# A change to a kernel

A Trainium2 kernel in Tile for eight cores. Each change is traced through the code before it is run; then its result is given, and at the end why.

## The inputs

From the reference program:

~~~python
kernel_name = 'mk_hybrid_d1_jaxref_r8_c8e238'
~~~

The reference program's inputs, by name, type and shape, before any split over the cores:

~~~text
L0_attn_a_x: bfloat16 [4, 512, 256]
L0_attn_a_W_Q: bfloat16 [16, 256, 128]
L0_attn_a_W_K: bfloat16 [16, 256, 128]
L0_attn_a_W_V: bfloat16 [16, 256, 128]
L0_attn_a_W_O: bfloat16 [16, 128, 256]
L0_attn_a_b_Q: bfloat16 [16, 128]
L0_attn_a_b_K: bfloat16 [16, 128]
L0_attn_a_b_V: bfloat16 [16, 128]
L0_attn_a_b_O: bfloat16 [256]
L0_attn_b_Wqa: bfloat16 [256, 64]
L0_attn_b_Wqb: bfloat16 [64, 3072]
L0_attn_b_Wkva: bfloat16 [256, 128]
L0_attn_b_Wkvb: bfloat16 [64, 4096]
L0_attn_b_Wout: bfloat16 [2048, 256]
L0_ffn_conv_w: bfloat16 [256, 2]
L0_ffn_Wq: bfloat16 [256, 128]
L0_ffn_Wk: bfloat16 [256, 128]
L0_ffn_Wv: bfloat16 [256, 256]
L0_ffn_Wg: bfloat16 [256, 256]
L0_ffn_router_w: bfloat16 [16, 16, 2]
L0_ffn_Wout: bfloat16 [256, 256]
~~~

## The kernel

This version passes the check below.

~~~python
import contextlib
import numpy as np
import ml_dtypes
import concourse.bass as bass
from concourse import mybir
F32 = mybir.dt.float32
BF = mybir.dt.bfloat16
I32 = mybir.dt.int32
AF = mybir.ActivationFunctionType
ALU = mybir.AluOpType
AX = mybir.AxisListType
GROUP = [list(range(8))]
EPS = 1e-5
def input_shard_spec():
    b = ("core_a", "core_b")
    h = ("hbm", None)
    return {
        "L0_attn_a_x": (b, None, None),
        "L0_attn_a_W_Q": ("hbm", None, None),
        "L0_attn_a_W_K": ("hbm", None, None),
        "L0_attn_a_W_V": ("hbm", None, None),
        "L0_attn_a_W_O": ("hbm", None, None),
        "L0_attn_a_b_Q": h,
        "L0_attn_a_b_K": h,
        "L0_attn_a_b_V": h,
    }
def _tables():
    pos = np.arange(512, dtype=np.float64)
    th = 10000.0 ** (-2.0 * np.arange(32) / 64.0)
    ang = pos[:, None] * th[None, :]
    cos = np.repeat(np.cos(ang), 2, axis=1)
    sin = np.repeat(np.sin(ang), 2, axis=1)
    rope = np.zeros((8, 128, 2, 64), np.float32)
    for c in range(8):
        p = 8 * np.arange(64) + c
        rope[c, :64, 0] = cos[p].T
        rope[c, 64:, 0] = cos[p].T
        rope[c, :64, 1] = sin[p].T
        rope[c, 64:, 1] = sin[p].T
    mask = np.zeros((8, 128, 16), np.float32)
    for c in range(8):
        for k in range(128):
            for i in range(16):
                mask[c, k, i] = 1.0 if 8 * (k % 16) + k // 16 <= 8 * i + c else 0.0
    inv = 10000.0 ** (-np.arange(0, 8, 2) / 8.0)
    rel = np.zeros((128, 8), np.float32)
    for ch in range(128):
        f = inv[ch % 4]
        for d in range(4):
            rel[ch, d] = np.cos(d * f)
            rel[ch, 4 + d] = np.sin(d * f)
    ident = np.eye(128, dtype=np.float32)
    hs = np.zeros((128, 2, 128), np.float32)
    for q in range(128):
        for v in range(256):
            if q // 8 == v // 16:
                hs[q, v // 128, v % 128] = 1.0
    st = np.zeros((128, 2, 4, 64), np.float32)
    eb = np.zeros((64, 4, 2, 128), np.float32)
    for v in range(256):
        for t in range(4):
            st[v % 128, v // 128, t, 16 * t + v // 16] = 1.0 / 16.0
            eb[16 * t + v // 16, t, v // 128, v % 128] = 1.0
    lc = np.zeros((64, 65), np.float32)
    for p in range(64):
        for m in range(64):
            lc[p, m] = 1.0 if p % 16 == m % 16 and p // 16 <= m // 16 else 0.0
        lc[p, 64] = (p // 16 + 1) / 2.0
    return rope, mask, rel, ident, hs, st, eb, lc
def kernel(tc, ins, outs):
    nc = tc.nc
    A = lambda n: ins["L0_attn_a_" + n]
    B = lambda n: ins["L0_attn_b_" + n]
    Fi = lambda n: ins["L0_ffn_" + n]
    out = outs[0]
    rope_np, mask_np, rel_np, ident_np, hs_np, st_np, eb_np, lc_np = _tables()
    bf = lambda a: a.astype(ml_dtypes.bfloat16)
    t_rope = nc.inline_tensor(rope_np, name="t_rope")
    t_mask = nc.inline_tensor(bf(mask_np), name="t_mask")
    kp = 8 * (np.arange(128) % 16) + np.arange(128) // 16
    t_dmask = nc.inline_tensor((kp[:, None] <= kp[None, :]).astype(np.float32), name="t_dmask")
    t_rel = nc.inline_tensor(rel_np, name="t_rel")
    t_idf = nc.inline_tensor(ident_np, name="t_idf")
    t_idb = nc.inline_tensor(bf(ident_np), name="t_idb")
    t_hs = nc.inline_tensor(hs_np, name="t_hs")
    t_eb = nc.inline_tensor(eb_np, name="t_eb")
    t_lc = nc.inline_tensor(lc_np, name="t_lc")
    t_st = nc.inline_tensor(st_np, name="t_st")
    with (
        tc.sbuf_pool(name="const", bufs=1) as cp,
        tc.sbuf_pool(name="small", bufs=4) as sp,
        tc.psum_pool(name="ps", bufs=8) as pp,
    ):
        def bank(shape, dt=F32):
            return pp.tile(shape, dt, name="bank", tag="bank")
        a_stack = contextlib.ExitStack()
        ap = a_stack.enter_context(tc.sbuf_pool(name="attn", bufs=1))
        wp = a_stack.enter_context(tc.sbuf_pool(name="attn_w", bufs=2))
        x_p = ap.tile([128, 4, 256], BF, name="x_p")
        for t in range(4):
            eng = (nc.sync, nc.scalar)[t % 2]
            eng.dma_start(out=x_p[:, t], in_=A("x")[0, 128 * t:128 * t + 128].rearrange("(i c) d -> c i d", c=8))
        idf = cp.tile([128, 128], F32, name="idf")
        idb = cp.tile([128, 128], BF, name="idb")
        wq = ap.tile([128, 8, 2, 128], BF, name="wq")
        wk = ap.tile([128, 8, 2, 128], BF, name="wk")
        wv = ap.tile([128, 8, 2, 128], BF, name="wv")
        wo = ap.tile([128, 8, 256], BF, name="wo")
        nc.sync.dma_start(out=idb[:], in_=t_idb[:, :])
        def load_w(w, n, h0):
            nc.sync.dma_start(out=w[:, h0:h0 + 4], in_=A(n)[h0:h0 + 4].rearrange("h (p c) e -> p h c e", c=2))
        b8 = ap.tile([8, 3, 128], BF, name="b8")
        load_w(wq, "W_Q", 0)
        load_w(wk, "W_K", 0)
        for n, nm in enumerate(("b_Q", "b_K", "b_V")):
            nc.sync.dma_start(out=b8[:, n], in_=A(nm)[:, :])
        load_w(wv, "W_V", 0)
        dmask = ap.tile([128, 128], F32, name="dmask")
        nc.sync.dma_start(out=dmask[:], in_=t_dmask[:, :])
        load_w(wv, "W_V", 4)
        load_w(wq, "W_Q", 4)
        load_w(wk, "W_K", 4)
        nc.sync.dma_start(out=wo[:], in_=A("W_O").rearrange("h e f -> e h f"))
        bo_b = ap.tile([128, 256], BF, name="bo_b")
        nc.sync.dma_start(out=bo_b[:], in_=A("b_O")[None, :].broadcast_to((128, 256)))
        nc.sync.dma_start(out=idf[:], in_=t_idf[:, :])
        fq = cp.tile([128, 2, 128], BF, name="fq")
        fk = cp.tile([128, 2, 128], BF, name="fk")
        fks = cp.tile([128, 2, 128], BF, name="fks")
        fv = cp.tile([128, 2, 256], BF, name="fv")
        fg = cp.tile([128, 2, 256], BF, name="fg")
        for w, nm in ((fq, "Wq"), (fk, "Wk"), (fv, "Wv"), (fg, "Wg")):
            nc.sync.dma_start(out=w[:], in_=Fi(nm).rearrange("(p c) e -> p c e", c=2))
        fo = cp.tile([128, 2, 256], BF, name="fo")
        nc.sync.dma_start(out=fo[:], in_=Fi("Wout").rearrange("(c p) f -> p c f", p=128))
        cwb = cp.tile([128, 2, 2], BF, name="cwb")
        nc.sync.dma_start(out=cwb[:], in_=Fi("conv_w").rearrange("(p c) k -> p c k", c=2))
        rwb = cp.tile([128, 256, 2], BF, name="rwb")
        nc.sync.dma_start(
            out=rwb[:].rearrange("p v k -> p (v k)"),
            in_=Fi("router_w").rearrange("h v k -> (h v k)")[None, :].broadcast_to((128, 512)),
        )
        rel = cp.tile([128, 8], F32, name="rel")
        nc.sync.dma_start(out=rel[:], in_=t_rel[:, :])
        hs = cp.tile([128, 2, 128], F32, name="hs")
        nc.sync.dma_start(out=hs[:], in_=t_hs[:, :, :])
        st = cp.tile([128, 2, 4, 64], F32, name="st")
        nc.sync.dma_start(out=st[:], in_=t_st[:, :, :, :])
        eb = cp.tile([64, 4, 2, 128], F32, name="eb")
        nc.sync.dma_start(out=eb[:], in_=t_eb[:, :, :, :])
        lc = cp.tile([64, 65], F32, name="lc")
        nc.sync.dma_start(out=lc[:], in_=t_lc[:, :])
        wqa = cp.tile([128, 2, 64], BF, name="wqa")
        nc.sync.dma_start(out=wqa[:], in_=B("Wqa").rearrange("(p c) r -> p c r", c=2))
        wkva = cp.tile([128, 2, 128], BF, name="wkva")
        nc.sync.dma_start(out=wkva[:], in_=B("Wkva").rearrange("(p c) r -> p c r", c=2))
        wqb = cp.tile([64, 16, 192], BF, name="wqb")
        nc.sync.dma_start(out=wqb[:], in_=B("Wqb").rearrange("r (h e) -> r h e", h=16))
        wkvb = cp.tile([64, 16, 256], BF, name="wkvb")
        nc.sync.dma_start(out=wkvb[:], in_=B("Wkvb").rearrange("r (h e) -> r h e", h=16))
        wob = cp.tile([128, 16, 256], BF, name="wob")
        nc.sync.dma_start(out=wob[:], in_=B("Wout").rearrange("(h e) f -> e h f", h=16))
        pid = nc.sync.partition_id()
        rope = cp.tile([128, 2, 64], F32, name="rope")
        nc.sync.dma_start(out=rope[:], in_=t_rope[bass.ds(pid, 1)].rearrange("o p k i -> (o p) k i"))
        cosb = cp.tile([128, 64], BF, name="cosb")
        nc.gpsimd.tensor_copy(cosb[:], rope[:, 0])
        mask = cp.tile([128, 16], BF, name="mask")
        nc.sync.dma_start(out=mask[:], in_=t_mask[bass.ds(pid, 1)].rearrange("o p i -> (o p) i"))
        mhalf = cp.tile([128, 2], F32, name="mhalf")
        nc.gpsimd.memset(mhalf[:], -0.5)
        warm = cp.tile([1, 1], F32, name="warm")
        nc.gpsimd.memset(warm[:], 0.0)
        nc.scalar.activation(warm[:], warm[:], AF.Exp)
        def rsqrt(dst, src, shape, iters=2):
            ib = sp.tile(shape, I32, name="rs_i", tag="rs_i%d" % shape[1])
            t = sp.tile(shape, F32, name="rs_t", tag="rs_t%d" % shape[1])
            nc.vector.tensor_scalar(ib[:], src.bitcast(I32), 1, None, ALU.logical_shift_right)
            nc.vector.tensor_scalar(ib[:], ib[:], -1.0, float(0x5F3759DF), ALU.mult, ALU.add)
            y = ib[:].bitcast(F32)
            for it in range(iters):
                o = dst if it == iters - 1 else y
                nc.vector.tensor_tensor(t[:], y, y, ALU.mult)
                nc.vector.scalar_tensor_tensor(t[:], t[:], -0.5, src, ALU.mult, ALU.mult)
                nc.vector.scalar_tensor_tensor(o, t[:], 1.5, y, ALU.add, ALU.mult)
        def layernorm(x3, xn3, P, n):
            s6 = sp.tile([P, n, 6], F32, name="s6", tag="s6")
            mv = sp.tile([P, n, 2], F32, name="mv", tag="mv")
            rs = sp.tile([P, n], F32, name="rs", tag="rs")
            ve = sp.tile([P, n], F32, name="ve", tag="ve")
            for t in range(n):
                nc.vector.bn_stats(s6[:, t], x3[:, t])
                nc.vector.bn_aggr(mv[:, t], s6[:, t])
                if t % 2:
                    nc.gpsimd.tensor_scalar(ve[:, t - 1:t + 1], mv[:, t - 1:t + 1, 1], EPS, None, ALU.add)
                    nc.gpsimd.tensor_tensor(rs[:, t - 1:t + 1], ve[:, t - 1:t + 1], mhalf[:P], ALU.pow)
            for t in range(n):
                nc.vector.tensor_scalar(xn3[:, t], x3[:, t], mv[:, t, 0:1], rs[:, t:t + 1], ALU.subtract, ALU.mult)
        xnf = ap.tile([128, 4, 256], F32, name="xnf", tag="xnf")
        layernorm(x_p[:], xnf[:], 128, 4)
        xnh = ap.tile([128, 4, 256], BF, name="xnh")
        xnl = ap.tile([128, 4, 256], BF, name="xnl")
        xh = ap.tile([128, 2, 512], BF, name="xh")
        xl = ap.tile([128, 2, 512], BF, name="xl")
        for t in range(4):
            nc.scalar.copy(xnh[:, t], xnf[:, t])
            (nc.vector, nc.gpsimd)[t % 2].tensor_tensor(xnl[:, t], xnf[:, t], xnh[:, t], ALU.subtract)
        for src, dst, eng in ((xnh, xh, nc.scalar.copy), (xnl, xl, nc.vector.tensor_copy)):
            ps = bank([128, 2, 512], BF)
            for t in range(4):
                for c in range(2):
                    nc.tensor.transpose(ps[:, c, 128 * t:128 * t + 128], src[:, t, c::2], idb[:])
            eng(dst[:], ps[:])
        xs = (xh, xl)
        bT = cp.tile([128, 3, 8], F32, name="bT")
        psb = bank([128, 3, 8], BF)
        for n in range(3):
            nc.tensor.transpose(psb[:, n], b8[:, n], idb[:8, :8])
        nc.vector.tensor_copy(bT[:], psb[:])
        bvT = ap.tile([128, 8], BF, name="bvT")
        nc.vector.tensor_copy(bvT[:], psb[:, 2])
        vh = ap.tile([128, 4, 8, 129], BF, name="vh")
        vl = ap.tile([128, 4, 8, 129], BF, name="vl")
        nc.gpsimd.memset(vl[:, :, :, 128:129], 0.0)
        nc.gpsimd.memset(vh[:, :, :, 128:129], 1.0)
        def proj_qk(h):
            qh, ql, kh, kl = (wp.tile([128, 512], BF, name=nm) for nm in ("qh", "ql", "kh", "kl"))
            for w, n, hi, lo in ((wq, 0, qh, ql), (wk, 1, kh, kl)):
                ps = bank([128, 512])
                k = 0
                for c in range(2):
                    for xx in xs:
                        nc.tensor.matmul(ps[:], lhsT=w[:, h, c], rhs=xx[:, c], start=(k == 0), stop=(k == 3))
                        k += 1
                nc.scalar.activation(hi[:], ps[:], AF.Identity, bias=bT[:, n, h:h + 1])
                nc.vector.scalar_tensor_tensor(lo[:], ps[:], bT[:, n, h:h + 1], hi[:], ALU.add, ALU.subtract)
            return qh, ql, kh, kl
        def proj_v(g, t):
            ps = bank([128, 4, 128])
            k = 0
            for c in range(2):
                for xx in xs:
                    nc.tensor.matmul(ps[:], lhsT=xx[:, c, 128 * t:128 * t + 128], rhs=wv[:, 4 * g:4 * g + 4, c], start=(k == 0), stop=(k == 3))
                    k += 1
            nc.scalar.copy(vh[:, t, 4 * g:4 * g + 4, 0:128], ps[:])
            nc.vector.tensor_tensor(vl[:, t, 4 * g:4 * g + 4, 0:128], ps[:], vh[:, t, 4 * g:4 * g + 4, 0:128], ALU.subtract)
        zh = ap.tile([128, 8, 4, 128], BF, name="zh")
        zl = ap.tile([128, 8, 4, 128], BF, name="zl")
        SC = 1.0 / float(np.sqrt(128.0))
        spans = [[(0, 0, 1), (1, 1, 1), (2, 2, 1), (3, 3, 1)], [(0, 1, 3), (2, 3, 1)], [(1, 2, 2)]]
        blk = {}
        for grp in spans:
            for (j, q0, nq) in grp:
                for q in range(nq):
                    blk[(j, q0 + q)] = len(blk)
        def scores(qh, ql, kh, kl):
            pf = wp.tile([128, 10, 128], F32, name="pf")
            ph = wp.tile([128, 10, 128], BF, name="ph")
            pl = wp.tile([128, 10, 128], BF, name="pl")
            at = 0
            for grp in spans:
                n0 = at
                ps = bank([128, 512])
                for (j, q0, nq) in grp:
                    o = (at - n0) * 128
                    k = 0
                    for kk, qq in ((kh, qh), (kh, ql), (kl, qh)):
                        nc.tensor.matmul(
                            ps[:, o:o + 128 * nq], lhsT=kk[:, 128 * j:128 * j + 128],
                            rhs=qq[:, 128 * q0:128 * (q0 + nq)], start=(k == 0), stop=(k == 2),
                        )
                        k += 1
                    at += nq
                nc.scalar.activation(pf[:, n0:at].rearrange("p a b -> p (a b)"), ps[:, 0:128 * (at - n0)], AF.Exp, scale=SC)
                if n0 == 0:
                    nc.gpsimd.tensor_tensor(pf[:, 0:4], pf[:, 0:4], dmask[:].unsqueeze(1).broadcast_to((128, 4, 128)), ALU.mult)
                nc.vector.tensor_copy(ph[:, n0:at], pf[:, n0:at])
                nc.gpsimd.tensor_tensor(pl[:, n0:at], pf[:, n0:at], ph[:, n0:at], ALU.subtract)
            return ph, pl
        def weighted(h, ph, pl):
            rc = sp.tile([128, 4], F32, name="rc")
            zn = wp.tile([128, 4, 128], F32, name="zn")
            znh = wp.tile([128, 4, 128], BF, name="znh")
            znl = wp.tile([128, 4, 128], BF, name="znl")
            for half in range(2):
                pz = bank([128, 2, 129])
                for qq in range(2):
                    q = 2 * half + qq
                    seq = []
                    for j in range(q + 1):
                        b = blk[(j, q)]
                        seq += [(ph, vh, b, j), (ph, vl, b, j), (pl, vh, b, j)]
                    for n, (p, v, b, j) in enumerate(seq):
                        nc.tensor.matmul(pz[:, qq], lhsT=p[:, b], rhs=v[:, j, h], start=(n == 0), stop=(n == len(seq) - 1))
                r2 = slice(2 * half, 2 * half + 2)
                nc.vector.reciprocal(rc[:, r2], pz[:, :, 128])
                nc.vector.tensor_tensor(zn[:, r2], pz[:, :, 0:128], rc[:, r2].unsqueeze(2).broadcast_to((128, 2, 128)), ALU.mult)
            nc.vector.tensor_copy(znh[:], zn[:])
            nc.gpsimd.tensor_tensor(znl[:], zn[:], znh[:], ALU.subtract)
            return znh, znl
        def transp(h, znh, znl):
            pt = bank([128, 2, 4, 128], BF)
            for n, z in enumerate((znh, znl)):
                for q in range(4):
                    nc.tensor.transpose(pt[:, n, q], z[:, q], idb[:])
            nc.scalar.copy(zh[:, h], pt[:, 0])
            nc.vector.tensor_copy(zl[:, h], pt[:, 1])
        xr = ap.tile([128, 4, 256], F32, name="xr")
        bo2 = ap.tile([128, 256], F32, name="bo2")
        def bias_rows():
            ps = bank([128, 256])
            for h in range(8):
                nc.tensor.matmul(ps[:], lhsT=bvT[:, h:h + 1].broadcast_to((128, 128)), rhs=wo[:, h], start=(h == 0), stop=(h == 7))
            nc.vector.scalar_tensor_tensor(bo2[:], bo_b[:], 0.5, ps[:], ALU.mult, ALU.add)
            for t in range(4):
                nc.vector.scalar_tensor_tensor(xr[:, t], x_p[:, t], 0.5, bo2[:], ALU.mult, ALU.add)
        po = [None] * 4
        def outproj(heads):
            for q in range(4):
                if po[q] is None:
                    po[q] = bank([128, 256])
                for h in heads:
                    for zz in (zh, zl):
                        nc.tensor.matmul(po[q][:], lhsT=zz[:, h, q], rhs=wo[:, h], start=(h == 0 and zz is zh), stop=(h == 7 and zz is zl))
        cw = cp.tile([128, 2, 2], F32, name="cw")
        rd = cp.tile([128, 256], F32, name="rd")
        wr = cp.tile([128, 2, 16], F32, name="wr")
        wvc = cp.tile([128, 2, 256], F32, name="wvc")
        vm = cp.tile([128, 2, 16], F32, name="vm")
        wvh = cp.tile([128, 2, 256], BF, name="wvh")
        wvl = cp.tile([128, 2, 256], BF, name="wvl")
        wrh = cp.tile([128, 2, 16, 8], BF, name="wrh")
        wrl = cp.tile([128, 2, 16, 8], BF, name="wrl")
        wth = cp.tile([128, 2, 4, 64], BF, name="wth")
        wtl = cp.tile([128, 2, 4, 64], BF, name="wtl")
        fof = cp.tile([128, 2, 256], F32, name="fof")
        lcb = cp.tile([64, 64], BF, name="lcb")
        nc.gpsimd.memset(wth[:], 0.0)
        nc.gpsimd.memset(wtl[:], 0.0)
        def ffn_prep():
            ks_src = fk[:].rearrange("p c (h two f) -> p c h two f", two=2, f=4)
            ks_dst = fks[:].rearrange("p c (h two f) -> p c h two f", two=2, f=4)
            for c in range(2):
                nc.gpsimd.tensor_copy(ks_dst[:, c, :, 0], ks_src[:, c, :, 1])
                nc.gpsimd.tensor_scalar(ks_dst[:, c, :, 1], ks_src[:, c, :, 0], -1.0, None, ALU.mult)
            nc.vector.tensor_copy(cw[:], cwb[:])
            nc.vector.tensor_copy(lcb[:], lc[:, 0:64])
            nc.scalar.copy(fof[:], fo[:])
            nc.vector.tensor_tensor(rd[:], rwb[:, :, 0], rwb[:, :, 1], ALU.subtract)
            for c in range(2):
                tmp = wvc[:, c]
                nc.vector.tensor_tensor(tmp, fv[:, c], rd[:], ALU.mult)
                nc.vector.tensor_reduce(wr[:, c], tmp.rearrange("p (h v) -> p h v", v=16), AX.X, ALU.add)
                nc.vector.tensor_reduce(vm[:, c], fv[:, c].rearrange("p (h v) -> p h v", v=16), AX.X, ALU.add)
                nc.vector.scalar_tensor_tensor(
                    wvc[:, c].rearrange("p (h v) -> p h v", v=16),
                    vm[:, c].unsqueeze(2).broadcast_to((128, 16, 16)), -1.0 / 16.0,
                    fv[:, c].rearrange("p (h v) -> p h v", v=16), ALU.mult, ALU.add,
                )
            nc.vector.tensor_copy(wvh[:], wvc[:])
            nc.gpsimd.tensor_tensor(wvl[:], wvc[:], wvh[:], ALU.subtract)
            for c in range(2):
                wb = wr[:, c].unsqueeze(2).broadcast_to((128, 16, 8))
                nc.vector.tensor_copy(wrh[:, c], wb)
                nc.vector.tensor_tensor(wrl[:, c], wb, wrh[:, c], ALU.subtract)
                for t in range(4):
                    nc.vector.tensor_copy(wth[:, c, t, 16 * t:16 * t + 16], wrh[:, c, :, 0])
                    nc.vector.tensor_copy(wtl[:, c, t, 16 * t:16 * t + 16], wrl[:, c, :, 0])
        qk = {0: proj_qk(0)}
        P, Z = {}, {}
        for it in range(10):
            if it < 8:
                P[it] = scores(*qk.pop(it))
            if it < 7:
                qk[it + 1] = proj_qk(it + 1)
            if it == 0:
                for t in range(4):
                    proj_v(0, t)
            elif it < 5:
                proj_v(1, it - 1)
            elif it == 5:
                bias_rows()
                ffn_prep()
            if 1 <= it < 9:
                Z[it - 1] = weighted(it - 1, *P.pop(it - 1))
            if it == 9:
                outproj(range(7))
            if it >= 2:
                transp(it - 2, *Z.pop(it - 2))
        outproj([7])
        snd = ap.tile([128, 4, 256], F32, name="snd", tag="xnf")
        for q in range(4):
            nc.vector.tensor_tensor(snd[:, q], po[q][:], xr[:, q], ALU.add)
        rcv = cp.tile([64, 8, 256], F32, name="rcv")
        with tc.collective(replica_groups=GROUP, shared_outs=[rcv[:]], sems=1) as cc:
            (sem,) = cc.sems
            inc = cc.remote_dma_broadcast_einops(rcv[:], snd[:], remote_sem=sem, rearrange="R (S p) q f -> S (q p) R f")
            cc.wait_inc(sem, inc, acquire=[rcv[:]])
        x1 = cp.tile([128, 2, 256], F32, name="x1")
        rv = rcv[:].rearrange("p (a b k) f -> p a b k f", a=2, b=2)
        nc.vector.tensor_tensor(x1[0:64, 0], rv[:, 0, 0, 0], rv[:, 0, 0, 1], ALU.add)
        nc.vector.tensor_tensor(x1[64:128, 0], rv[:, 0, 1, 0], rv[:, 0, 1, 1], ALU.add)
        nc.gpsimd.tensor_tensor(x1[64:128, 1], rv[:, 1, 1, 0], rv[:, 1, 1, 1], ALU.add)
        nc.vector.tensor_tensor(x1[0:64, 1], rv[:, 1, 0, 0], rv[:, 1, 0, 1], ALU.add)
        a_stack.close()
        b_stack = contextlib.ExitStack()
        bp = b_stack.enter_context(tc.sbuf_pool(name="late", bufs=1))
        fp = b_stack.enter_context(tc.sbuf_pool(name="ffn_w", bufs=1))
        wp = b_stack.enter_context(tc.sbuf_pool(name="late_w", bufs=2))
        wqT = cp.tile([128, 16, 64], BF, name="wqT")
        wkT = cp.tile([128, 16, 2, 64], BF, name="wkT")
        for g in range(2):
            ps = bank([128, 8, 64], BF)
            for h in range(8):
                nc.tensor.transpose(ps[:, h], wqb[:, 8 * g + h, 0:128], idb[:64, :64])
            nc.any.tensor_copy(wqT[:, 8 * g:8 * g + 8], ps[:])
        for g in range(4):
            ps = bank([128, 4, 2, 64], BF)
            for h in range(4):
                for s in range(2):
                    nc.tensor.transpose(ps[:, h, s], wkvb[:, 4 * g + h, 128 * s:128 * s + 128], idb[:64, :64])
            nc.any.tensor_copy(wkT[:, 4 * g:4 * g + 4], ps[:])
        wqn = cp.tile([64, 8, 2, 64], BF, name="wqn")
        for g in range(2):
            ps = bank([64, 8, 64])
            for h in range(8):
                nc.tensor.matmul(ps[:, h], lhsT=wqT[:, 8 * g + h], rhs=wkT[:, 8 * g + h, 0], start=True, stop=True)
            nc.any.tensor_copy(wqn[:, 4 * g:4 * g + 4].rearrange("p a b c -> p (a b) c"), ps[:])
        vo = cp.tile([128, 8, 256], BF, name="vo")
        for g in range(4):
            ps = bank([128, 2, 256])
            for m in range(2):
                for par in range(2):
                    h = 2 * (2 * g + m) + par
                    nc.tensor.matmul(ps[64 * par:64 * par + 64, m], lhsT=wkT[:, h, 1], rhs=wob[:, h], start=True, stop=True)
            nc.any.tensor_copy(vo[:, 2 * g:2 * g + 2], ps[:])
        wqp = cp.tile([64, 8, 2, 64], BF, name="wqp")
        wqs = cp.tile([64, 8, 2, 64], BF, name="wqs")
        wq4 = wqb[:].rearrange("p (a b) e -> p a b e", b=2)
        for par in range(2):
            src = wq4[:, :, par, 128:192]
            s2 = src.rearrange("p a (j two) -> p a j two", two=2)
            d2 = wqs[:, :, 1 - par].rearrange("p a (j two) -> p a j two", two=2)
            nc.gpsimd.tensor_copy(wqp[:, :, 1 - par], src)
            nc.gpsimd.tensor_scalar(d2[:, :, :, 0], s2[:, :, :, 1], -1.0, None, ALU.mult)
            nc.gpsimd.tensor_copy(d2[:, :, :, 1], s2[:, :, :, 0])
        wks = cp.tile([128, 2, 64], BF, name="wks")
        s2 = wkva[:, :, 64:128].rearrange("p c (j two) -> p c j two", two=2)
        d2 = wks[:].rearrange("p c (j two) -> p c j two", two=2)
        nc.gpsimd.tensor_scalar(d2[:, :, :, 0], s2[:, :, :, 1], -1.0, None, ALU.mult)
        nc.gpsimd.tensor_copy(d2[:, :, :, 1], s2[:, :, :, 0])
        def ffn(xin, xout, last):
            xn = fp.tile([128, 2, 256], F32, name="f_xn")
            layernorm(xin[:], xn[:], 128, 2)
            a = fp.tile([128, 2, 256], F32, name="f_a")
            u = fp.tile([128, 2, 256], F32, name="f_u")
            hf = fp.tile([128, 2, 256], F32, name="f_hf")
            hh = fp.tile([128, 2, 256], BF, name="f_hh")
            hl = fp.tile([128, 2, 256], BF, name="f_hl")
            for c in range(2):
                pt = bank([128, 256])
                for t in range(2):
                    nc.tensor.transpose(pt[:, 128 * t:128 * t + 128], xn[:, t, c::2], idf[:])
                nc.scalar.activation(a[:, c], pt[:], AF.Identity, scale=cw[:, c, 1:2])
                nc.vector.scalar_tensor_tensor(a[:, c, 64:256], pt[:, 0:192], cw[:, c, 0:1], a[:, c, 64:256], ALU.mult, ALU.add)
                nc.scalar.activation(u[:, c], a[:, c], AF.Tanh, scale=0.5)
                nc.vector.scalar_tensor_tensor(hf[:, c], u[:, c], 1.0, a[:, c], ALU.add, ALU.mult)
                nc.scalar.copy(hh[:, c], hf[:, c])
                nc.vector.tensor_tensor(hl[:, c], hf[:, c], hh[:, c], ALU.subtract)
            def proj(dst, w_hi, w_lo=None, lo=True):
                prods = [(w_hi, hh)] + ([(w_hi, hl)] if lo else []) + ([(w_lo, hh)] if w_lo is not None else [])
                k, end = 0, 2 * len(prods) - 1
                for c in range(2):
                    for w, x in prods:
                        nc.tensor.matmul(dst, lhsT=w(c), rhs=x[:, c], start=(k == 0), stop=(k == end))
                        k += 1
            pqk = bank([128, 2, 256])
            proj(pqk[:, 0], lambda c: fq[:, c])
            proj(pqk[:, 1], lambda c: fk[:, c])
            pks = bank([128, 2, 256])
            proj(pks[:, 0], lambda c: fks[:, c])
            proj(pks[:, 1], lambda c: wrh[:, c].rearrange("p h r -> p (h r)"), lambda c: wrl[:, c].rearrange("p h r -> p (h r)"))
            pd = bank([64, 2, 64])
            k = 0
            for t in range(4):
                for c in range(2):
                    for w, x in ((wth, hh), (wth, hl), (wtl, hh)):
                        nc.tensor.matmul(pd[:, 0], lhsT=w[:, c, t], rhs=x[:, c, 64 * t:64 * t + 64], start=(k == 0), stop=(k == 23))
                        k += 1
            pv = bank([128, 2, 256])
            for m in range(2):
                proj(pv[:, m], lambda c: wvh[:, c, 128 * m:128 * m + 128], lambda c: wvl[:, c, 128 * m:128 * m + 128])
            pg = bank([128, 2, 256])
            for m in range(2):
                proj(pg[:, m], lambda c: fg[:, c, 128 * m:128 * m + 128], lo=not last)
            uq = fp.tile([128, 256], F32, name="f_uq")
            q4 = fp.tile([128, 256], F32, name="f_q4")
            nc.scalar.activation(uq[:], pqk[:, 0], AF.Tanh, scale=0.25)
            nc.vector.scalar_tensor_tensor(q4[:], uq[:], 1.0, pqk[:, 0], ALU.add, ALU.mult)
            off = (0, 256, 448, 576)
            pr = fp.tile([128, 640], F32, name="f_pr")
            pa = [bank([128, 448]), bank([128, 448])]
            pb = bank([128, 2, 192])
            nc.vector.tensor_tensor(pr[:, 0:256], q4[:], pqk[:, 1], ALU.mult)
            for c in range(2):
                nc.tensor.matmul(pa[c][:, 0:256], lhsT=hs[:, c], rhs=pr[:, 0:256], start=True, stop=True)
            sg = fp.tile([128, 256], BF, name="f_sg")
            nc.vector.tensor_scalar(sg[:], pks[:, 1], 0.0, -0.5, ALU.is_ge, ALU.add)
            kds, sss = [], []
            for d in (1, 2, 3):
                w = 64 * (4 - d)
                kd = fp.tile([128, w], F32, name="f_kd%d" % d)
                ss = fp.tile([128, w], BF, name="f_ss%d" % d)
                nc.scalar.activation(kd[:], pqk[:, 1, 0:w], AF.Identity, scale=rel[:, d:d + 1])
                nc.gpsimd.tensor_tensor(ss[:], sg[:, 0:w], sg[:, 64 * d:256], ALU.mult)
                kds.append(kd)
                sss.append(ss)
            for d in (1, 2, 3):
                w = 64 * (4 - d)
                kd, ss = kds[d - 1], sss[d - 1]
                nc.vector.scalar_tensor_tensor(kd[:], pks[:, 0, 0:w], rel[:, 4 + d:5 + d], kd[:], ALU.mult, ALU.add)
                nc.vector.scalar_tensor_tensor(kd[:], ss[:], 0.0, kd[:], ALU.is_gt, ALU.mult)
                nc.vector.tensor_tensor(pr[:, off[d]:off[d] + w], q4[:, 64 * d:256], kd[:], ALU.mult)
                for c in range(2):
                    if d == 1:
                        nc.tensor.matmul(pa[c][:, 256:448], lhsT=hs[:, c], rhs=pr[:, 256:448], start=True, stop=True)
                    if d == 3:
                        nc.tensor.matmul(pb[:, c], lhsT=hs[:, c], rhs=pr[:, 448:640], start=True, stop=True)
            vs = fp.tile([128, 2, 256], F32, name="f_vs")
            nc.scalar.copy(vs[:], pv[:])
            ob = fp.tile([128, 2, 256], F32, name="f_ob")
            tm = fp.tile([128, 2, 384], F32, name="f_tm")
            for c in range(2):
                nc.vector.tensor_tensor(ob[:, c], pa[c][:, 0:256], vs[:, c], ALU.mult)
            for c in range(2):
                nc.vector.tensor_tensor(tm[:, c, 0:192], pa[c][:, 256:448], vs[:, c, 0:192], ALU.mult)
            nc.vector.tensor_tensor(ob[:, :, 64:256], ob[:, :, 64:256], tm[:, :, 0:192], ALU.add)
            nc.vector.tensor_tensor(tm[:, :, 192:320], pb[:, :, 0:128], vs[:, :, 0:128], ALU.mult)
            nc.vector.tensor_tensor(tm[:, :, 320:384], pb[:, :, 128:192], vs[:, :, 0:64], ALU.mult)
            nc.vector.tensor_tensor(ob[:, :, 128:256], ob[:, :, 128:256], tm[:, :, 192:320], ALU.add)
            nc.vector.tensor_tensor(ob[:, :, 192:256], ob[:, :, 192:256], tm[:, :, 320:384], ALU.add)
            sq = fp.tile([128, 2, 256], F32, name="f_sq")
            for c in range(2):
                nc.scalar.activation(sq[:, c], ob[:, c], AF.Square)
            rows = [sp.tile([64, 64], F32, name="f_w%d" % n) for n in range(4)]
            ab, s2, cnt, w0 = rows
            sb = sp.tile([64, 64], BF, name="f_sb")
            nc.vector.tensor_scalar(sb[:], pd[:, 0], 0.0, -0.5, ALU.is_ge, ALU.add)
            nc.tensor.matmul(pd[:, 1], lhsT=lcb[:], rhs=sb[:], start=True, stop=True)
            nc.scalar.activation(ab[:], pd[:, 0], AF.Abs)
            nc.scalar.activation(ab[:], ab[:], AF.Exp, scale=-0.5)
            nc.vector.tensor_scalar(s2[:], ab[:], 1.0, None, ALU.add)
            nc.vector.scalar_tensor_tensor(cnt[:], pd[:, 1], 2.0, sb[:], ALU.mult, ALU.mult)
            nc.vector.scalar_tensor_tensor(cnt[:], cnt[:], lc[:, 64:65], s2[:], ALU.add, ALU.mult)
            nc.vector.scalar_tensor_tensor(w0[:], cnt[:], 2048.0 * EPS, cnt[:], ALU.mult, ALU.mult)
            ug = fp.tile([128, 2, 256], F32, name="f_ug")
            nc.scalar.activation(ug[:], pg[:], AF.Tanh, scale=0.25)
            nc.vector.scalar_tensor_tensor(ug[:], ug[:], 1.0, pg[:], ALU.add, ALU.mult)
            og = fp.tile([128, 2, 256], F32, name="f_og")
            nc.gpsimd.tensor_tensor(og[:], ob[:], ug[:], ALU.mult)
            pw = bank([64, 64])
            for c in range(2):
                for t in range(4):
                    nc.tensor.matmul(pw[:], lhsT=st[:, c, t], rhs=sq[:, c, 64 * t:64 * t + 64], start=(c == 0 and t == 0), stop=(c == 1 and t == 3))
            wv_ = sp.tile([64, 64], F32, name="f_wv")
            nc.vector.tensor_tensor(wv_[:], pw[:], w0[:], ALU.add)
            rs = sp.tile([64, 64], F32, name="f_rs")
            rsqrt(rs[:], wv_[:], [64, 64])
            pbc = bank([128, 2, 256])
            yf = fp.tile([128, 2, 256], BF if last else F32, name="f_yf%d" % last)
            for c in range(2):
                for t in range(4):
                    nc.tensor.matmul(pbc[:, c, 64 * t:64 * t + 64], lhsT=eb[:, t, c], rhs=rs[:], start=True, stop=True)
                nc.vector.tensor_tensor(yf[:, c], og[:, c], pbc[:, c], ALU.mult)
            wout = fo if last else fof
            for t in range(2):
                po = bank([128, 256])
                for c in range(2):
                    nc.tensor.matmul(po[:], lhsT=yf[:, c, 128 * t:128 * t + 128], rhs=wout[:, c], start=(c == 0), stop=(c == 1))
                nc.vector.scalar_tensor_tensor(xout[:, t], po[:], 0.25, xin[:, t], ALU.mult, ALU.add)
        x2 = cp.tile([128, 2, 256], F32, name="x2")
        ffn(x1, x2, 0)
        xn = wp.tile([128, 2, 256], BF, name="b_xn")
        layernorm(x2[:], xn[:], 128, 2)
        pt = bank([128, 2, 2, 128], BF)
        for t in range(2):
            for c in range(2):
                nc.tensor.transpose(pt[:, c, t], xn[:, t, c::2], idb[:])
        xT = bp.tile([128, 2, 256], BF, name="b_xT")
        nc.vector.tensor_copy(xT[:], pt[:].rearrange("p c t i -> p c (t i)"))
        pk = bank([128, 256])
        pk2 = bank([128, 256])
        pq = bank([64, 256])
        for c in range(2):
            nc.tensor.matmul(pk[:], lhsT=wkva[:, c], rhs=xT[:, c], start=(c == 0), stop=(c == 1))
        for c in range(2):
            nc.tensor.matmul(pk2[64:128], lhsT=wks[:, c], rhs=xT[:, c], start=(c == 0), stop=(c == 1))
        for c in range(2):
            nc.tensor.matmul(pq[:], lhsT=wqa[:, c], rhs=xT[:, c], start=(c == 0), stop=(c == 1))
        kown = cp.tile([128, 4, 64], BF, name="kown")
        nc.scalar.copy(kown[0:64], pk[0:64].rearrange("p (t i) -> p t i", t=4))
        kt1 = wp.tile([128, 4, 64], F32, name="kt1")
        kt2 = wp.tile([128, 4, 64], F32, name="kt2")
        rb = lambda s, k, n: rope[s, k].unsqueeze(1).broadcast_to((s.stop - s.start, n, 64))
        hi64 = slice(64, 128)
        nc.vector.tensor_tensor(kt1[hi64], pk[hi64].rearrange("p (t i) -> p t i", t=4), rb(hi64, 0, 4), ALU.mult)
        nc.vector.tensor_tensor(kt2[hi64], pk2[hi64].rearrange("p (t i) -> p t i", t=4), rb(hi64, 1, 4), ALU.mult)
        nc.vector.tensor_tensor(kown[hi64], kt1[hi64], kt2[hi64], ALU.add)
        k1 = cp.tile([128, 8, 4, 64], BF, name="k1")
        with tc.collective(replica_groups=GROUP, shared_outs=[k1[:]], sems=1) as cc:
            (sem,) = cc.sems
            inc = cc.remote_dma_broadcast_einops(k1[:], kown[:], remote_sem=sem, repeat="R p t i -> S p R t i")
            cc.wait_inc(sem, inc, acquire=[k1[:]])
        qa = bp.tile([64, 256], BF, name="qa")
        nc.scalar.copy(qa[:], pq[:])
        qE = bp.tile([128, 16, 8, 16], BF, name="qE")
        qO = bp.tile([128, 16, 8, 16], BF, name="qO")
        for g in range(4):
            pn = bank([128, 2, 256])
            pp1 = bank([128, 2, 256])
            pp2 = bank([128, 2, 256])
            for m in range(2):
                a = 2 * g + m
                for dst, w in ((pp1, wqp), (pp2, wqs), (pn, wqn)):
                    nc.tensor.matmul(dst[:, m], lhsT=w[:, a].rearrange("p b c -> p (b c)"), rhs=qa[:], start=True, stop=True)
            def perm(ap):
                return ap.rearrange("p m (b i) -> p b m i", i=16)
            aa = slice(2 * g, 2 * g + 2)
            t0 = wp.tile([128, 8, 64], BF, name="q_t0")
            t1 = wp.tile([128, 8, 64], BF, name="q_t1")
            t2 = wp.tile([128, 8, 64], BF, name="q_t2")
            nc.scalar.copy(t0[:], pp1[:].rearrange("p m (t i) -> p (m t) i", i=64))
            nc.vector.tensor_tensor(t2[:], pp2[:].rearrange("p m (t i) -> p (m t) i", i=64), rb(slice(0, 128), 1, 8), ALU.mult)
            nc.vector.tensor_tensor(t1[:], t0[:], cosb[:].unsqueeze(1).broadcast_to((128, 8, 64)), ALU.mult)
            t1v = perm(t1[:].rearrange("p (m t) i -> p m (t i)", m=2))
            t2v = perm(t2[:].rearrange("p (m t) i -> p m (t i)", m=2))
            nc.vector.tensor_tensor(qO[0:64, :, aa], t1v[0:64], t2v[0:64], ALU.add)
            nc.gpsimd.tensor_tensor(qE[64:128, :, aa], t1v[64:128], t2v[64:128], ALU.add)
            pnv = perm(pn[:])
            nc.scalar.copy(qE[0:64, :, aa], pnv[0:64])
            nc.scalar.copy(qO[64:128, :, aa], pnv[64:128])
        kE = bp.tile([128, 4, 4, 8, 16], BF, name="kE")
        kO = bp.tile([128, 4, 4, 8, 16], BF, name="kO")
        ca = bp.tile([128, 4, 4, 65], BF, name="ca")
        nc.gpsimd.memset(ca[:, :, :, 64:65], 1.0)
        oT = bp.tile([128, 8, 4, 64], BF, name="oT")
        SB = 1.0 / float(np.sqrt(192.0))
        x3 = cp.tile([128, 2, 256], F32, name="x3")
        first = (0, 4, 8, 7)
        on = {}
        def b_keys(b):
            kv = k1[:, :, b].rearrange("p c (j i) -> p j c i", i=16)
            nc.vector.tensor_copy(kE[:, b], kv)
            nc.vector.tensor_copy(kO[64:128, b], kv[0:64])
            nc.vector.tensor_copy(kO[0:64, b], kv[64:128])
            pc = bank([128, 4, 64], BF)
            for j in range(4):
                nc.tensor.transpose(pc[:, j], kE[0:64, b, j].rearrange("p c i -> p (c i)"), idb[:64, :64])
            nc.vector.tensor_copy(ca[:, b, :, 0:64], pc[:])
        def b_scores(b, par):
            kk, qq = ((kE, qE), (kO, qO))[par]
            P = wp.tile([128, 10, 8, 16], BF, name="P")
            for at, js in ((0, (0,)), (4, (1, 3)), (8, (2,))):
                ps = bank([128, 4, 8, 16])
                n = 0
                for j in js:
                    nc.tensor.matmul(
                        ps[:, n:n + 4 - j], lhsT=kk[:, b, j].rearrange("p c i -> p (c i)"),
                        rhs=qq[:, 4 * b + j:4 * b + 4], start=True, stop=True,
                    )
                    n += 4 - j
                nc.scalar.activation(P[:, at:at + n], ps[:, 0:n], AF.Exp, scale=SB)
                for j in js:
                    eng = nc.gpsimd if j in (0, 3) else nc.vector
                    eng.tensor_tensor(P[:, first[j]], P[:, first[j]], mask[:].unsqueeze(1).broadcast_to((128, 8, 16)), ALU.mult)
            return P
        def b_weighted(b, par, P):
            po = bank([128, 4, 65])
            for jq in range(4):
                for n, j in enumerate(range(jq, -1, -1)):
                    nc.tensor.matmul(po[:, jq], lhsT=P[:, first[j] + jq - j].rearrange("p a i -> p (a i)"), rhs=ca[:, b, j], start=(n == 0), stop=(n == jq))
            rc = sp.tile([128, 4], F32, name="b_rc")
            nc.vector.reciprocal(rc[:], po[:, :, 64])
            on[b, par] = wp.tile([128, 4, 64], BF, name="on%d" % par)
            nc.vector.tensor_tensor(on[b, par][:], po[:, :, 0:64], rc[:].unsqueeze(2).broadcast_to((128, 4, 64)), ALU.mult)
        def b_transp(b):
            pto = bank([128, 4, 8, 16], BF)
            for par in range(2):
                for jq in range(4):
                    nc.tensor.transpose(pto[64 * par:64 * par + 64, jq].rearrange("p h i -> p (h i)"), on[b, par][:, jq], idb[:])
            nc.vector.tensor_copy(oT[:, :, b].rearrange("p h (j i) -> p j h i", i=16), pto[:])
        def b_out(t):
            pf_ = bank([128, 256])
            for a in range(8):
                nc.tensor.matmul(pf_[:], lhsT=oT[:, a, 2 * t:2 * t + 2].rearrange("p b i -> p (b i)"), rhs=vo[:, a], start=(a == 0), stop=(a == 7))
            nc.vector.tensor_tensor(x3[:, t], pf_[:], x2[:, t], ALU.add)
        Ps = {}
        for n in range(11):
            if n < 8:
                if n % 2 == 0:
                    b_keys(n // 2)
                Ps[n] = b_scores(n // 2, n % 2)
            if 1 <= n <= 8:
                b_weighted((n - 1) // 2, (n - 1) % 2, Ps.pop(n - 1))
            if n >= 3 and n % 2:
                b_transp((n - 3) // 2)
            if n in (6, 10):
                b_out((n - 6) // 4)
        x4 = bp.tile([128, 2, 256], BF, name="x4")
        ffn(x3, x4, 1)
        fin = cp.tile([128, 8, 2, 256], BF, name="fin")
        with tc.collective(replica_groups=GROUP, shared_outs=[fin[:]], sems=1) as cc:
            (sem,) = cc.sems
            inc = cc.remote_dma_broadcast_einops(fin[:], x4[:], remote_sem=sem, repeat="R p t f -> S p R t f")
            cc.wait_inc(sem, inc, acquire=[fin[:]])
        for t in range(4):
            eng = (nc.sync, nc.scalar)[t % 2]
            h = t % 2
            eng.dma_start(out=out[t].rearrange("(i c) f -> i c f", c=8), in_=fin[64 * h:64 * h + 64, :, t // 2])
        b_stack.close()
~~~

## The check

Each version is built for the chip and then run in the instruction-level simulator with its race detector on. The run must end, and the outputs must be finite and agree with the reference within bounds. A version can fail by a data race, a semaphore race, a deadlock, NaN or inf, wrong values, a read of memory that it has not written, or a refusal by the build. The simulator fills memory that was never written with NaN and refuses most reads of bytes that still belong to an earlier tile. Tile gives a tile its slot at its first write; tiles of one tag take their slots in the order in which the code first writes them, while other ready work may be reordered; a deadlock over slots is found when the kernel is built. The race detector takes semaphore waits and drains, with what follows from them, as order. Queue order serves between TensorE's matmuls and transposes, except in the row-tile case below; on another engine it does not order a compute instruction's write after an earlier compute instruction's read, whatever the distance. It also counts as data races, when nothing orders them, two engines on one PSUM bank and 32-partition quadrant, reads included; two matmuls from different row tiles of one tiling mode into one bank and quadrant; and two Pool instructions in which different Q7 cores both read or both write the same 16 partitions, the cores being counted from each operand's start partition. A wait on an engine's compute instruction covers its earlier compute instructions. Most reads of SBUF or PSUM bytes last written under another tensor's name are refused, padding included.

## Change 1, to the kernel above

~~~diff
--- before.py
+++ after.py
@@ -172,6 +172,16 @@
         warm = cp.tile([1, 1], F32, name="warm")
         nc.gpsimd.memset(warm[:], 0.0)
         nc.scalar.activation(warm[:], warm[:], AF.Exp)
+        def keep_warm(after, n):
+            sh = after.shape
+            ps = bank([128, 512])
+            v = after.bitcast(BF)
+            w = v.shape[-1]
+            rhs = v if w >= 512 else v.unsqueeze(1).broadcast_to((sh[0], 512 // w, w))
+            if w > 512:
+                rhs = v[:, 0:512]
+            for _ in range(n):
+                nc.tensor.matmul(ps[:], lhsT=idb[:sh[0]], rhs=rhs, start=True, stop=True)
         def rsqrt(dst, src, shape, iters=2):
             ib = sp.tile(shape, I32, name="rs_i", tag="rs_i%d" % shape[1])
             t = sp.tile(shape, F32, name="rs_t", tag="rs_t%d" % shape[1])
@@ -444,6 +454,7 @@
             nc.gpsimd.tensor_copy(wqp[:, :, 1 - par], src)
             nc.gpsimd.tensor_scalar(d2[:, :, :, 0], s2[:, :, :, 1], -1.0, None, ALU.mult)
             nc.gpsimd.tensor_copy(d2[:, :, :, 1], s2[:, :, :, 0])
+        keep_warm(vo[:, 7], 14)
         wks = cp.tile([128, 2, 64], BF, name="wks")
         s2 = wkva[:, :, 64:128].rearrange("p c (j two) -> p c j two", two=2)
         d2 = wks[:].rearrange("p c (j two) -> p c j two", two=2)
@@ -451,6 +462,7 @@
         nc.gpsimd.tensor_copy(d2[:, :, :, 1], s2[:, :, :, 0])
         def ffn(xin, xout, last):
             xn = fp.tile([128, 2, 256], F32, name="f_xn")
+            keep_warm(xin[:, 1], 8)
             layernorm(xin[:], xn[:], 128, 2)
             a = fp.tile([128, 2, 256], F32, name="f_a")
             u = fp.tile([128, 2, 256], F32, name="f_u")
@@ -467,6 +479,7 @@
                 nc.vector.scalar_tensor_tensor(hf[:, c], u[:, c], 1.0, a[:, c], ALU.add, ALU.mult)
                 nc.scalar.copy(hh[:, c], hf[:, c])
                 nc.vector.tensor_tensor(hl[:, c], hf[:, c], hh[:, c], ALU.subtract)
+            keep_warm(a[:, 0], 5)
             def proj(dst, w_hi, w_lo=None, lo=True):
                 prods = [(w_hi, hh)] + ([(w_hi, hl)] if lo else []) + ([(w_lo, hh)] if w_lo is not None else [])
                 k, end = 0, 2 * len(prods) - 1
@@ -539,6 +552,7 @@
             nc.vector.tensor_tensor(tm[:, :, 320:384], pb[:, :, 128:192], vs[:, :, 0:64], ALU.mult)
             nc.vector.tensor_tensor(ob[:, :, 128:256], ob[:, :, 128:256], tm[:, :, 192:320], ALU.add)
             nc.vector.tensor_tensor(ob[:, :, 192:256], ob[:, :, 192:256], tm[:, :, 320:384], ALU.add)
+            keep_warm(tm[:, 0, 0:256], 6)
             sq = fp.tile([128, 2, 256], F32, name="f_sq")
             for c in range(2):
                 nc.scalar.activation(sq[:, c], ob[:, c], AF.Square)
@@ -565,6 +579,7 @@
             wv_ = sp.tile([64, 64], F32, name="f_wv")
             nc.vector.tensor_tensor(wv_[:], pw[:], w0[:], ALU.add)
             rs = sp.tile([64, 64], F32, name="f_rs")
+            keep_warm(wv_[:], 8)
             rsqrt(rs[:], wv_[:], [64, 64])
             pbc = bank([128, 2, 256])
             yf = fp.tile([128, 2, 256], BF if last else F32, name="f_yf%d" % last)
@@ -581,6 +596,7 @@
         x2 = cp.tile([128, 2, 256], F32, name="x2")
         ffn(x1, x2, 0)
         xn = wp.tile([128, 2, 256], BF, name="b_xn")
+        keep_warm(x2[:, 1], 8)
         layernorm(x2[:], xn[:], 128, 2)
         pt = bank([128, 2, 2, 128], BF)
         for t in range(2):
~~~

### Trace

1. The hunks in order:
 - `keep_warm(after, n)` is new. It takes one `bank([128, 512])` tile of tag "bank" (2 KiB, one whole bank), views `after` as BF, and issues n matmuls with `lhsT=idb[:sh[0]]`, `start=True, stop=True`.
 - `keep_warm(vo[:, 7], 14)` comes after the wqp/wqs copies.
 - `keep_warm(xin[:, 1], 8)` sits at the head of `ffn`, so it serves x1 and later x3.
 - `keep_warm(a[:, 0], 5)` comes before `proj`.
 - `keep_warm(tm[:, 0, 0:256], 6)` comes after the `ob` sums.
 - `keep_warm(wv_[:], 8)` comes before `rsqrt`.
 - `keep_warm(x2[:, 1], 8)` comes before `layernorm(x2[:], xn[:], 128, 2)`. No semaphore is written by hand and nothing is removed.

2. Shapes, call by call.
 - vo[:, 7] is BF [128, 256], so the bitcast keeps w = 256 and rhs = [128, 2, 256] by broadcast: 512 moving columns.
 - x1[:, 1], x3[:, 1], x2[:, 1] and a[:, 0] are F32 [128, 256]. As BF they become [128, 512], w = 512, and rhs = v.
 - tm[:, 0, 0:256] is F32 with step 1 inside a 384-element row, so it becomes [128, 512].
 - wv_ is F32 [64, 64], which becomes [64, 128]. rhs = [64, 4, 128] and lhsT = idb[0:64], a [64, 128] operand. K = 64 matches on both sides.
 - Every output is [128, 512] fp32 = 2048 bytes, one bank. `w > 512` never holds. Output 512 against rhs 2x256 or 4x128 agrees in count. The passing lines always give the two the same dimensions, so whether the builder demands that cannot be read here. The deciding check is not printed.

3. Who wrote the bytes?
 - idb comes from the DMA of t_idb.
 - vo[:, 7] is written by `nc.any.tensor_copy(vo[:, 2 * g:2 * g + 2], ps[:])` at g = 3, covering 6 and 7.
 - x1[:, 1] is written in halves: 64:128 by gpsimd and 0:64 by vector. x3[:, 1] comes from `b_out(1)` at n = 10. x2[:, 1] comes from the first ffn at t = 1.
 - a[:, 0] is fully written by the Identity activation, then 64:256 is updated.
 - tm[:, 0, 0:192] comes from the pa product, and 192:320 from the pb product, so 0:256 is covered. wv_ is written by the add just above. No byte is unwritten, and all reads are under the owner's name.

4. Could a new bank tile close a slot cycle?
 - Eight slots exist. In ffn the order is W(xin), pt, pt, W(a), pqk, pks, pd, pv, pg, pa0, pa1, pb.
 - From pqk to pb that is eight live tiles. W(a) needs only a[:, 0] and its five matmuls, then releases with no reader, so pb gets its place.
 - W(tm) comes next, ready once tm[:, 0, 0:256] is written. That needs pa, pb, vs and pv only. pqk and pks have their last reads in the kd and pr work, which precedes tm. W(tm) therefore has slots and waits on nothing behind it.
 - pd[:, 1] waits on sb from pd[:, 0], which is not upstream of tm. Even if TensorE keeps code order, W(tm) before pd[:, 1] makes no ring.
 - pw, then W(wv_), then pbc: W(wv_) needs wv_, which needs pw and w0. w0 needs pd[:, 1], issued earlier in code. No cycle appears.
 - The first W(vo) has all earlier banks drained by copies, and W(x2) follows po with its readers before it.

5. Orders and banks. The n matmuls of one call write the same bank from the same row tile; matmuls finish in program order, so this is no conflict. No other engine touches that bank until release. For K = 64 calls the row tile is the lower half, while neighbours write other bank tiles; "different row tiles" in one bank could arise only across a release, which Tile tracks. Later readers and rewriters of tm (second ffn) or a wait through Tile's dependencies. That gives no race.

6. Does leftover data in those banks hurt later users? Each later group opens with `start=True` or is a transpose, and the Trainium skill's PSUM page states that a first_mm matmul overwrites where it writes. Leftovers, even non-finite ones, do not leak. The final outputs stay as before.

7. What values do the new matmuls stream? The bitcast is a reinterpretation, not a cast. Each F32 word yields two BF elements: the high half is a truncated value and finite, while the low half is the word's bits 15..0. Those are low mantissa bits, read as sign, 8 exponent bits and 7 mantissa bits. An exponent of 255 occurs when bits 14..7 are all ones, about 1 word in 256.
 - x1[:, 1] holds 128 x 256 = 32768 words. They are fp32 sums of outproj partials and bias rows, with full mantissas. About 128 of them read as Inf or NaN.
 - The product is identity.T @ v: for such a column the 127 off-diagonal terms are 0 x Inf or 0 x NaN = NaN, so the whole column of `ps` is NaN.
 - x2, x3, a and tm behave alike; wv_ has 4096 words, about 16 hits. Only vo is genuine BF and clean.

8. Is there a line that discards or masks this? `rhs = v` takes both halves with unit step, so nothing picks the upper half. `ps` is never read, so NaN stays inside the bank. What remains is whether the run stops on NaN in a matmul operand or result. The listed check speaks of finite outputs, while its failure classes include NaN "on the way". The exact rule is not printed.

9. Weighing. Ownership, slots, bank order and operand sizes all close. The one certain effect is non-finite numbers streamed and produced on every schedule, first at `keep_warm(xin[:, 1], 8)` in the first ffn, where rhs is x1's raw bits. If the run watches intermediates it stops there; if only outputs are judged, the version passes with unchanged results. The forecast is NaN or inf on the way, with a pass as the main alternative.

Verdict before the run: it produces NaN or inf (chance of passing: 42 in 100).

### Result

The version produced NaN or inf.

~~~text
concourse.bass_interp.WorkerFailure: Worker process crashed during simulation: 1 (exit code 1), 2 (exit code 1), 3 (exit code 1), 4 (exit code 1), 5 (exit code 1), 7 (exit code 1), 8 (exit code 1)
Worker 1 raised bass_rust.NonfiniteError: x1_1320 has 127 nan elements, 0.19378662109375%
(The other workers' errors are in this exception's `raised`, and on stderr.)
~~~

## Trying a fix

Step 7 found it: NonfiniteError names x1_1320, and 127 of the 128 x 512 BF elements of x1[:, 1] are 0.19378662109375%. The mantissa halves are read as numbers. The repair tried streams only upper halves, in `keep_warm`, which serves x3, a, tm, wv_ and x2 too.

~~~diff
--- before.py
+++ after.py
@@ -175,10 +175,10 @@
         def keep_warm(after, n):
             sh = after.shape
-            ps = bank([128, 512])
             v = after.bitcast(BF)
+            if v.shape[-1] != sh[-1]:
+                v = v[:, 1::2]
             w = v.shape[-1]
-            rhs = v if w >= 512 else v.unsqueeze(1).broadcast_to((sh[0], 512 // w, w))
-            if w > 512:
-                rhs = v[:, 0:512]
+            ps = bank([128, 512 // w, w])
+            rhs = v.unsqueeze(1).broadcast_to((sh[0], 512 // w, w))
             for _ in range(n):
                 nc.tensor.matmul(ps[:], lhsT=idb[:sh[0]], rhs=rhs, start=True, stop=True)
~~~

The odd BF elements hold sign, exponent and upper mantissa, so a finite F32 word gives a finite operand. Widths become 256, or 64 for wv_, and broadcasting still gives 512 columns in one bank, now with matching output dimensions. Bank order, counts and readers stay the same. The new risks are a strided slice after a bitcast, or a second fault hidden behind the early stop; both look small. Chance of passing: 88 in 100.

The patched version passed the check.

The pass confirms that the stream of upper halves ends the non-finite operands, at every F32 caller, since all go through `keep_warm`; the patched version was not run on a chip. It cures the operand and adds no order. All six calls and their counts stay; what it gives up is streaming the low halves. The reshaped `ps` was not tested alone, so the run does not prove that it was needed. The code shows no other place to mend.

## Why change 1 failed

The rule comes from the message: a non-finite operand stops the run even though `ps` has no reader. Before the change no matmul read an F32 tile as BF; the two bitcasts, both in `rsqrt`, go between F32 and I32 and give no matmul a BF operand.

On a chip only the checker objects: nothing reads `ps`, and by the Trainium skill's PSUM page a first_mm matmul overwrites what an earlier one left (not run).

The trace in hindsight. The forecast was right, by the right cause. Step 7 decided it, with the place named in step 9.

One detail of step 7 is false: "the whole column of `ps` is NaN". Where an Inf is the column's one non-finite element, the 127 other rows become NaN and its own row stays Inf; a NaN does fill all 128.

Step 5 leans on Tile at a release, which it need not do. What settles that point without it is that the operands of every matmul and transpose start at partition 0, so two row tiles of one tiling mode never meet.

Step 8 left open whether a non-finite operand in a dead bank stops the run; the message settles that it does. Its quoted words "on the way" are not in the check, which lists only "NaN or inf". Step 2's doubt about matching dimensions is settled for the build: the failing version reached simulation with the two-dimensional `ps` and the broadcast rhs. The patched version makes the dimensions match, so its pass says nothing more on that. It keeps the same calls, with one bank each.

To carry over. When an added dummy matmul streams an F32 tile through a bitcast to bf16, work out what the low halves decode to: with full mantissas about one in 256 is Inf or NaN, and this simulator stops on it even if the result is never read.
